# A change to a kernel

A Trainium2 kernel in raw Bass. Each change is traced through the code before it is run; then its result is given, and at the end why.

## The inputs

From the reference program:

~~~python
kernel_name = 'mk_decoder_preln_d1_seqx_r8_85ac7c'
~~~

The reference program's inputs, by name, type and shape:

~~~text
x: float32 [4, 256, 128]
ctx_1024: float32 [4, 1601, 128]
mask_Bx1xSxS2_ff0: float32 [4, 1, 256, 1601]
L0_attn_w_qkv: float32 [3072, 128]
L0_attn_w_proj: float32 [128, 1024]
L0_attn_b_proj: float32 [128]
L0_xattn_wo_w: float32 [128, 128]
L0_xattn_wo_b: float32 [128]
L0_ffn_Wgate: float32 [128, 8]
L0_ffn_bgate: float32 [8]
L0_ffn_W1: float32 [8, 128, 256]
L0_ffn_b1: float32 [8, 256]
L0_ffn_W2: float32 [8, 128, 256]
L0_ffn_b2: float32 [8, 256]
L0_ffn_Wg: float32 [8, 256, 256]
L0_ffn_bg: float32 [8, 256]
L0_ffn_Wl: float32 [8, 256, 256]
L0_ffn_bl: float32 [8, 256]
L0_ffn_W3: float32 [8, 256, 128]
L0_ffn_b3: float32 [8, 128]
~~~

## The kernel

This version passes the check below. Parts that the changes do not touch are left out, as marked.

~~~python
import concourse.bass as bass
from concourse import mybir
from contextlib import ExitStack
F32 = mybir.dt.float32
BF16 = mybir.dt.bfloat16
I16 = mybir.dt.int16
U32 = mybir.dt.uint32
ALU = mybir.AluOpType
ACT = mybir.ActivationFunctionType
AX = mybir.AxisListType
RMAX = bass.bass_isa.ReduceOp.max
B, S, D = 4, 256, 128
T = B * S
NT = T // 128
S2 = 1601
KT = (S2 + 127) // 128
KFULL = S2 // 128
KTAIL = S2 - KFULL * 128
H, DH = 16, 64
HP = H // 2
XD = D // H
HG = H // 4
NE, FF = 8, 256
NG = 2 * HG
FXP = 4096.0
NUDGE = 1.0 + 2.0 ** -22
LN_EPS = 1e-5
LOWEST = -3.0e38
MAGIC = 1.5 * 2.0 ** 23
OUT_TILES = ((0, S // 128), (S // 128, NT))
FFN_TILES = ((0, NT - S // 128), (NT - S // 128, NT))
PRODUCTS = ((0, 0), (1, 0), (2, 0), (0, 1), (1, 1), (0, 2), (1, 2))
KROWS = 8 * 7
SHIFT = KROWS
SROWS = KROWS + 3
BURST = 12
GROUPS = B * HG
STEPS = KT * GROUPS
PAIRS = STEPS
CHUNK = 512
REST = S2 - 3 * CHUNK
LEAD = 22
SETTLED = 4
FINISH = (4, 7, 9)
def event_of(n):
    return 2 * (n // 3) + (n % 3 == 2)
EVENTS = event_of(2 * STEPS - 1) + 1
def halves(e):
    return (3 * (e // 2) + 2,) if e % 2 else (3 * (e // 2), 3 * (e // 2) + 1)
def pairs_at(e):
    return range(LEAD + 3 * e // 4, LEAD + 3 * (e + 1) // 4)
def maxima_after(p):
    s, late = divmod(p - (KT - 1) - SETTLED, KT)
    return s if late == 0 and 0 <= s < GROUPS else None
def finish_at(e):
    for b in range(B - 1):
        late = e - event_of(2 * KT * HG * (b + 1) - 1)
        if late in FINISH:
            return b, FINISH.index(late)
    return None
def slot_table():
    order = []
    def pair_of_chunks(p):
        if p < PAIRS:
            order.append(("chunks", p))
        if maxima_after(p) is not None:
            order.append(("maxima", maxima_after(p)))
    for p in range(LEAD):
        pair_of_chunks(p)
    for e in range(EVENTS):
        for p in pairs_at(e):
            pair_of_chunks(p)
        if finish_at(e):
            order.append(("finish",) + finish_at(e))
    order += [("finish", B - 1, piece) for piece in range(3)]
    return {key: n for n, key in enumerate(order)}
SLOT = slot_table()
QUERIES_AT = KT + SETTLED - 1
X2_AT = event_of(2 * (KT * (GROUPS - 2) + KT - 2))
class Chain:
    def __init__(self, eng, sem):
        self.eng, self.sem, self.base, self.n = eng, sem, 0, 0
    def step(self, ins):
        self.n += 1
        ins.then_inc(self.sem, 1)
        self.eng.wait_ge(self.sem, self.base + self.n)
    def later(self, ins):
        self.n += 1
        ins.then_inc(self.sem, 1)
    def join(self):
        self.eng.wait_ge(self.sem, self.base + self.n)
    def repetition(self, start, i, steps):
        self.base, self.n = start + i * steps, 0
    def after(self, start, repetitions, steps):
        assert self.n == steps, (self.n, steps)
        self.base, self.n = start + repetitions * steps, 0
def wait(eng, semaphore, value):
    if not isinstance(value, int) or value > 0:
        eng.wait_ge(semaphore, value)
def settle(eng, tally, i):
    if not isinstance(i, int):
        eng.sem_inc(tally, 1)
def batch_of(hp, b, steps):
    n = b + steps
    return (hp, n) if 0 <= n < B else (hp + 1, n - B) if n >= B else (hp - 1, n + B)
def repeat(eng, count, body):
    body(0)
    with eng.Fori(1, count - 1) as i:
        body(i)
    body(count - 1)
def decoder_layer(nc, x, ctx_in, mask, w_qkv, w_proj, b_proj, wo_w, wo_b, Wgate, bgate,
                  W1, b1, W2, b2, Wg, bg, Wl, bl, W3, b3, out):
    stack = ExitStack()
    with stack:
        def sb(name, shape, dt=F32):
            return stack.enter_context(nc.sbuf_tensor(name, shape, dt))
        def sem(name):
            return stack.enter_context(nc.semaphore(name))
        ident = sb("ident", [128, 128])
        x_in = sb("x_in", [128, NT, D])
        x1 = sb("x1", [128, NT, D])
        acc = x_in
        xn = sb("xn", [128, NT, D])
        xnT = sb("xnT", [128, T])
        stats = sb("stats", [128, NT, 6])
        meanvar = sb("meanvar", [128, NT, 2])
        var_eps = sb("var_eps", [128, NT])
# ... lines 128 to 166 left out
        mask_sb = sb("mask_sb", [128, 2, S2])
        v_nat = mask_sb[:, :, :].rearrange("p t k -> p (t k)")[:, 0:KT * D].rearrange("p (t d) -> p t d", t=KT)
        v_next = sb("v_next", [128, KT, D])
        VW = XD + 1
        v_aug = sb("v_aug", [128, KT, H * VW + 32 - VW])
        wpT = sb("wpT", [128, HP, D])
        region_k = sb("region_k", [128, 8 * S2])
# ... lines 174 to 177 left out
        at = 0
        def cut(region, size):
            nonlocal at
            at += size
            return region[:, at - size:at]
        qf = cut(region_p, T)
        kf = cut(region_p, T)
# ... lines 185 to 195 left out
        pT = cut(region_p, 2 * 3 * CHUNK).rearrange("p (u c) -> p u c", u=2)
        v_odd = cut(region_p, KT * (H * VW + 32 - VW)).rearrange("p (t c) -> p t c", t=KT)
        xoT = cut(region_p, HG * S).rearrange("p (g q) -> p g q", g=HG)
        cnat = cut(region_p, 2 * D).rearrange("p (t d) -> p t d", t=2)
# ... lines 200 to 213 left out
        region_g = sb("region_g", [128, HP * T])
        oT = region_g[:, :].rearrange("p (h t) -> p h t", h=HP)
        at = 0
        w1_sb = cut(region_g, 2 * FF).rearrange("p (u f) -> p u f", u=2)
# ... lines 218 to 224 left out
        pair = [stack.enter_context(nc.psum_tensor(f"pair{i}", [128, 1024], F32)) for i in range(4)]
        st_bank = (pair[2][:, 0:512], pair[2][:, 512:1024], pair[3][:, 0:512])
        def qkv_home(hp, c):
            return pair[(2, 0, 1)[c]] if isinstance(hp, int) and hp == 0 else pair[2]
        kimg = nc.dram_tensor("kimg", (B, 128, HP, S2), BF16, kind="Internal").ap()
# ... lines 230 to 247 left out
        dve_step = sem("dve_step")
# ... lines 249 to 277 left out
        proj_mm = sem("proj_mm")
        x1_made = sem("x1_made")
        qpads_made = sem("qpads_made")
        qhigh_made = sem("qhigh_made")
# ... lines 282 to 288 left out
        slot_done = sem("slot_done")
# ... lines 290 to 322 left out
        CTX_ORDER = (2, 3, 0, 1)
        ctx_home = (v_nat, v_next, v_nat, v_next)
        def ctx_load(eng, b, home, signal):
            eng.dma_start(home[:, 0:KFULL, :],
                          ctx_in[b, 0:KFULL * 128, :].rearrange("(t p) d -> p t d", p=128)).then_inc(signal, 16)
            eng.dma_start(home[0:KTAIL, KFULL, :], ctx_in[b, KFULL * 128:S2, :]).then_inc(signal, 16)
        def expert_load(sp, e, u):
            sp.dma_start(w1_sb[:, u, :], W1[e]).then_inc(wexp_loaded[u], 16)
            sp.dma_start(w2_sb[:, u, :], W2[e]).then_inc(wexp_loaded[u], 16)
            sp.dma_start(wg_sb[:, u, :, :], Wg[e].rearrange("(k p) f -> p k f", p=128)).then_inc(wexp_loaded[u], 16)
            sp.dma_start(wl_sb[:, u, :, :], Wl[e].rearrange("(k p) f -> p k f", p=128)).then_inc(wexp_loaded[u], 16)
            sp.dma_start(w3_sb[:, u, :, :], W3[e].rearrange("(k p) f -> p k f", p=128)).then_inc(wexp_loaded[u], 16)
# ... lines 335 to 351 left out
            def weights_load(hp):
                sp.wait_ge(w_T, hp)
                sp.dma_start(wnat[:, :, :], w_rows[bass.ds(hp * 128, 128), :, :]).then_inc(wnat_loaded, 16)
            def image_store(k):
                sp.wait_ge(kparts_made, k + 1)
                for p, (i, j) in enumerate(PRODUCTS):
                    for a in range(2):
                        sp.dma_start(kimg[CTX_ORDER[k], 64 * a + 8 * p:64 * a + 8 * p + 8, :, :].rearrange("d h k -> h d k"),
                                     kparts[64 * a:64 * a + 64, k % 2, j, :]).then_inc(kimg_written[k % 2], 16)
# ... lines 361 to 366 left out
            def ones_load(u):
                for a in range(2):
                    sp.dma_start(kstack[64 * a + SHIFT:64 * a + SROWS, u, :, :],
                                 ones.unsqueeze(1).broadcast_to([SROWS - SHIFT, HP, S2])).then_inc(ones_loaded, 16)
# ... lines 371 to 379 left out
            def shift_load(s):
                b, g = divmod(s, HG)
                sp.wait_ge(slot_done, SLOT["maxima", s] + 1)
                for a in range(2):
                    sp.dma_start(qstack[b][64 * a + SHIFT:64 * a + SROWS, 2 * g:2 * g + 2, :].rearrange("i j q -> i (j q)"),
                                 nmT[12 * a:12 * a + 12, s % 2, :]).then_inc(shift_loaded, 16)
# ... lines 386 to 398 left out
        def _(pool):
# ... lines 400 to 410 left out
            def split(parts, rest, src, signal):
                for i in range(3):
                    if i < 2:
                        chain.step(pool.tensor_copy(parts[:, i, :], src))
                        chain.step(pool.tensor_tensor(rest, src, parts[:, i, :], ALU.subtract))
                        src = rest
                    else:
                        pool.tensor_copy(parts[:, i, :], src).then_inc(signal, 1)
            def move_values(nat, home, signal):
                for rows, tiles in ((128, slice(0, KFULL)), (KTAIL, slice(KFULL, KT))):
                    dst = home[0:rows, tiles, 0:H * VW].rearrange("p t (h c) -> p t h c", h=H)
                    src = nat[0:rows, tiles, :].rearrange("p t (h c) -> p t h c", h=H)
                    pool.tensor_copy(dst[:, :, :, 0:XD], src).then_inc(signal, 1)
            for k, b in enumerate(CTX_ORDER):
                pool.wait_ge(ctxT_made, 2 * k + 2)
                if k >= 2:
                    pool.wait_ge(kimg_written[k % 2], 224)
                split(kparts[:, k % 2, :, :], ctxT[:, k, :], ctxT[:, k, :], kparts_made)
            move_values(v_nat, v_aug, v_moved)
            pool.wait_ge(v_moved, 2)
            def keys_load(b):
                for a in range(2):
                    pool.dma_start(kstack[64 * a:64 * a + KROWS, b % 2, :, :],
                                   kimg[b, 64 * a:64 * a + KROWS, :, :]).then_inc(keys_loaded[b % 2], 16)
            def probe_load(u, slot):
                pool.dma_start(mask_sb[:, slot, :], mask_tiles[u // 2, u % 2]).then_inc(probe_loaded[slot], 16)
            probe_load(0, 0)
            probe_load(NT - 1, 1)
            for k in range(2):
                pool.wait_ge(kimg_written[k], 448)
            keys_load(0)
            keys_load(1)
            for u in range(1, NT - 1):
                pool.wait_ge(probe_made, u)
                probe_load(u, 0)
            def mask_load(b):
                for t in range(2):
                    pool.dma_start(masks[b % 2][:, t, :], mask_tiles[b, t]).then_inc(mask_loaded[t], 16)
            pool.wait_ge(probe_made, NT)
            mask_load(0)
            pool.wait_ge(o_made, B * HP)
            pool.memset(qnat_0.rearrange("p t h (a r) -> p (t h) a r", a=2)[:, :, :, KROWS:64], 0.0).then_inc(qpads_made, 1)
            pool.wait_ge(proj_mm, 2)
            pool.memset(qnat_123.rearrange("p t h (a r) -> p (t h) a r", a=2)[:, :, :, KROWS:64], 0.0).then_inc(qpads_made, 1)
            pool.wait_ge(any_made, 1)
            pool.partition_all_reduce(mask_flag[:, :], mask_any[:, :], 128, RMAX).then_inc(flag_made, 1)
            def mask_clamp(b, t):
                pool.wait_ge(mask_loaded[t], 16 * (b + 1))
                tile = masks[b % 2][:, t, :]
                pool.tensor_scalar(tile, tile, LOWEST, None, ALU.max).then_inc(mclamp_made, 1)
            def split_maxima(s):
                pool.wait_ge(nmax_made, s + 1)
                if s >= 2:
                    pool.wait_ge(slot_done, SLOT["maxima", s - 2] + 1)
                part = nparts[:, s % 2, :].rearrange("p (a i r) -> p a i r", a=2, i=3)
                src, rest = (home[:, s % 2, :].rearrange("p (a r) -> p a r", a=2) for home in (nmax, nrest))
                chain.step(pool.tensor_copy(part[:, :, 0, :], src))
                chain.step(pool.tensor_tensor(rest, src, part[:, :, 0, :], ALU.subtract))
                chain.step(pool.tensor_copy(part[:, :, 1, :], rest))
                chain.step(pool.tensor_tensor(rest, rest, part[:, :, 1, :], ALU.subtract))
                pool.tensor_copy(part[:, :, 2, :], rest).then_inc(nparts_made, 1)
            for t in range(2):
                mask_clamp(0, t)
            pool.wait_ge(xn_made, 3)
            xn_later = xn[:, 2:NT, :].rearrange("p t (h a d) -> p (t h) a d", a=2, d=XD)
            qn_later = qnat_123.rearrange("p t h (a r) -> p (t h) a r", a=2)
            def rows_of(p):
                return qn_later[:, :, :, 8 * p:8 * p + 8]
            chain.step(pool.tensor_copy(rows_of(0), xn_later))
            chain.step(pool.tensor_tensor(xn_later, xn_later, rows_of(0), ALU.subtract))
            pool.tensor_copy(rows_of(3), rows_of(0)).then_inc(qnat_made[1], 1)
            pool.tensor_copy(rows_of(5), rows_of(0)).then_inc(qnat_made[1], 1)
            chain.step(pool.tensor_copy(rows_of(1), xn_later))
            chain.step(pool.tensor_tensor(xn_later, xn_later, rows_of(1), ALU.subtract))
            pool.tensor_copy(rows_of(4), rows_of(1)).then_inc(qnat_made[1], 1)
            pool.tensor_copy(rows_of(6), rows_of(1)).then_inc(qnat_made[1], 1)
            pool.tensor_copy(rows_of(2), xn_later).then_inc(qnat_made[1], 1)
            split_maxima(0)
            pool.wait_ge(x1_made, 2)
            mask_load(1)
            pool.memset(v_odd, 1.0).then_inc(v_odd_set, 1)
            pool.wait_ge(v_odd_set, 1)
            pool.wait_ge(ctx_loaded[1], 64)
            for s in range(1, GROUPS):
                split_maxima(s)
                b, g = divmod(s, HG)
                if 1 <= b < B - 1 and g == 0:
                    pool.wait_ge(st_mm, event_of(2 * KT * HG * b - 1) + 1)
                    keys_load(b + 1)
                    mask_load(b + 1)
                if b + 1 < B and g in (1, 2):
                    mask_clamp(b + 1, g - 1)
                if b + 1 < B and g == 2:
                    if b:
                        pool.wait_ge(v_loaded, 32 * b)
                        pool.wait_ge(xpv_mm, KT * HG * b)
                    move_values(v_next, v_heads[(b + 1) % 2], v_moved)
                    if b + 2 < B:
                        pool.wait_ge(v_moved, 2 * (b + 2))
                        ctx_load(pool, b + 2, v_next, v_loaded)
        @block.tensor
        def _(pe):
            pe.wait_ge(ident_made, 1)
            pe.wait_ge(wproj_loaded, 16)
            wproj_nat = x1[:, :, :].rearrange("p t d -> p (t d)")
            for n in range(HP):
                last = pe.transpose(pair[3][:, n * 128:(n + 1) * 128], wproj_nat[:, n * 128:(n + 1) * 128], ident[:, :])
            last.then_inc(wproj_T, 1)
            def ctx_transposes(k, pairs):
                pe.wait_ge(ctx_loaded[k % 2], 32 * (k // 2 + 1))
                for half, tiles in enumerate((range(0, 8), range(8, KT))):
                    if k:
                        pe.wait_ge(ctxT_made, 2 * k + half)
                        pe.wait_ge(qkv_rounded, 3 + min(k + 1, 3))
                    for t in tiles:
                        rows = 128 if t < KFULL else KTAIL
                        c = (t % 8) * 128
                        last = pe.transpose(pair[pairs[half]][:, c:c + rows], ctx_home[k][0:rows, t, :], ident[0:rows, 0:rows])
                    last.then_inc(ctx_T, 1)
            def xn_transposes(n, home, tiles):
                pe.wait_ge(xn_made, n)
                for i, t in enumerate(range(*tiles)):
                    last = pe.transpose(home[:, i * 128:(i + 1) * 128], xn[:, t, :], ident[:, :])
                last.then_inc(xn_T, 1)
            ctx_transposes(0, (0, 1))
            xn_transposes(1, pair[2], (0, NT))
            pe.wait_ge(wpT_made, 1)
# ... lines 538 to 540 left out
            def weights_T(hp):
                pe.wait_ge(wnat_loaded, 16 * (hp + 1))
                if isinstance(hp, int) and hp == 0:
                    pe.wait_ge(smallT_made, 2)
                for c in range(3):
                    last = pe.transpose(pair[3][:, c * 128:(c + 1) * 128], wnat[:, c, :], ident[:, :])
                last.then_inc(w_T, 1)
# ... lines 548 to 560 left out
            def project_v(hp):
                if not (isinstance(hp, int) and hp == 0):
                    pe.wait_ge(qkv_rounded, 3 * hp + 2)
                if isinstance(hp, int) and hp == 1:
                    pe.wait_ge(ctxT_made, 4)
                for t in range(NT):
                    last = pe.matmul(qkv_home(hp, 2)[:, t * 128:(t + 1) * 128], xnT[:, t * 128:(t + 1) * 128],
                                     wT[:, 256:384], start=True, stop=True)
                last.then_inc(qkv_mm, 1)
            def dots(hp, b):
                s = B * hp + b
                if b == 0:
                    pe.wait_ge(qkv_made, 3 * hp + 2)
                wait(pe, dots_rounded, s)
                for h in range(2):
                    rows = slice(64 * h, 64 * h + 64)
                    for t in range(2):
                        last = pe.matmul(pair[0][:, h * 512 + t * 256:h * 512 + (t + 1) * 256],
                                         qf[rows, b * S + t * 128:b * S + (t + 1) * 128],
                                         kf[rows, b * S:(b + 1) * S], start=True, stop=True)
                last.then_inc(dots_mm, 1)
            def attn_transposes(hp, b):
                s = B * hp + b
                pe.wait_ge(attn_made, s + 1)
                wait(pe, attnT_made, s)
                for h in range(2):
                    for t in range(2):
                        for k in range(2):
                            c = h * 512 + k * 256 + t * 128
                            a = (2 * h + t) * 256 + k * 128
                            last = pe.transpose(pair[1][:, c:c + 128], attn[:, b % 2, a:a + 128], ident[:, :])
                last.then_inc(attn_T, 1)
            def attn_values(hp, b):
                s = B * hp + b
                if b == 0:
                    pe.wait_ge(qkv_made, 3 * hp + 3)
                pe.wait_ge(attnT_made, s + 1)
                wait(pe, o_rounded, s)
                for k in range(2):
                    for h in range(2):
                        last = pe.matmul(pair[3][64 * h:64 * h + 64, 512:768], vf[:, 2 * b + k, 64 * h:64 * h + 64],
                                         attnT[:, h * 512 + k * 256:h * 512 + (k + 1) * 256],
                                         start=(k == 0), stop=(k == 1))
                last.then_inc(pv_mm, 1)
            weights_T(0)
            project_qk(0, 0)
            pe.wait_ge(ctxT_made, 2)
            project_qk(0, 1)
            project_v(0)
            dots(0, 0)
            dots(0, 1)
            def head_pair(hp):
                first, last = (isinstance(hp, int) and hp == end for end in (0, HP - 1))
                for b in range(B):
                    if b == 0 and not last:
                        weights_T(hp + 1)
                    if b == 2 and not last:
                        project_v(hp + 1)
                        attn_values(hp, 1)
                    if b + 2 < B or not last:
                        dots(*batch_of(hp, b, 2))
                    if b < 2 and not last:
                        project_qk(hp + 1, b)
                    if (b or not first) and (b != 2 or last):
                        attn_values(*batch_of(hp, b, -1))
                    attn_transposes(hp, b)
                    if first and b:
                        ctx_transposes(b, (2, 2))
            repeat(pe, HP, head_pair)
            attn_values(HP - 1, B - 1)
            def queries_T(b, home):
                if b == 0:
                    pe.wait_ge(qnat_made[0], 5)
                    pe.wait_ge(qpads_made, 1)
                else:
                    pe.wait_ge(qnat_made[1], 5)
                    pe.wait_ge(qpads_made, 2)
                wait(pe, qstack_made, b - 1)
                for t in range(2):
                    for h in range(HP):
                        c = h * S + t * 128
                        last = pe.transpose(home[:, :].bitcast(BF16)[:, c:c + 128],
                                            qnat_0[:, t, h, :] if b == 0 else qnat_123[:, 2 * (b - 1) + t, h, :], identb[:, :])
                last.then_inc(q_T, 1)
            pe.wait_ge(o_made, B * HP)
            for c, tiles in enumerate(OUT_TILES):
                for i, t in enumerate(range(*tiles)):
                    if c and t == NT - 1:
                        queries_T(0, pair[2])
                    for n in range(HP):
                        last = pe.matmul(pair[1 - c][:, i * 128:(i + 1) * 128], oT[:, n, t * 128:(t + 1) * 128],
                                         wpT[:, n, :], start=(n == 0), stop=(n == HP - 1))
                last.then_inc(proj_mm, 1)
            def burst(bank):
                for _ in range(BURST):
                    pe.matmul(bank.rearrange("k (j q) -> k j q", j=4), identb[:, :],
                              identb[:, :].unsqueeze(1).broadcast_to([128, 4, 128]), start=True, stop=True)
            def chunks(p, masked):
                n, (s, c), home = SLOT["chunks", p], divmod(p, KT), pair[SLOT["chunks", p] % 2]
                b, g = divmod(s, HG)
                if g == 0 and c == 0:
                    pe.wait_ge(keys_loaded[b % 2], 32 * (b // 2 + 1))
                    pe.wait_ge(qstack_made, b + 1)
                    if masked:
                        pe.wait_ge(mclamp_made, 2 * b + 2)
                wait(pe, slot_done, n - 1)
                def one(a, r, at, k0, size):
                    j, q = divmod(r, 2)
                    out_ = home[:, a * 512 + at:a * 512 + at + size]
                    last = pe.matmul(out_, qstack[b][64 * a:64 * a + KROWS, 2 * g + j, q * 128:(q + 1) * 128],
                                     kstack[64 * a:64 * a + KROWS, b % 2, 2 * g + j, k0:k0 + size], start=True, stop=True)
                    if masked:
                        last = pe.matmul(out_, ident[:, :], masks[b % 2][:, q, k0:k0 + size], start=False, stop=True,
                                         skip_group_check=True)
                    return last
                if c < KT - 1:
                    for a in range(2):
                        last = one(a, c // 3, 0, c % 3 * CHUNK, CHUNK)
                else:
                    for r in range(4):
                        for a in range(2):
                            last = one(a, r, r * REST, 3 * CHUNK, REST)
                last.then_inc(slot_full, 1)
            def maxima_T(s):
                n = SLOT["maxima", s]
                pe.wait_ge(nparts_made, s + 1)
                wait(pe, slot_done, n - 1)
                pe.transpose(pair[n % 2][:, :].bitcast(BF16)[0:24, 0:128], nparts[:, s % 2, :], identb[:, :]).then_inc(slot_full, 1)
            def pair_of_chunks(p, masked):
                if p < PAIRS:
                    chunks(p, masked)
                if maxima_after(p) is not None:
                    maxima_T(maxima_after(p))
            def tile_scores(e, masked):
                wait(pe, expt_made, e - 1)
                for n in halves(e):
                    s, t = divmod(n // 2, KT)
                    if t == 0:
                        if s == 0:
                            pe.wait_ge(ones_loaded, 64)
                        pe.wait_ge(shift_loaded, 32 * (s + 1))
                for j in range(2):
                    for n in halves(e):
                        (s, t), a = divmod(n // 2, KT), n % 2
                        b, g = divmod(s, HG)
                        rows = 128 if t < KFULL else KTAIL
# ... lines 707 to 717 left out
            def tile_values(m):
                s, t = divmod(m, KT)
                b, g = divmod(s, HG)
                rows = 128 if t < KFULL else KTAIL
# ... lines 722 to 726 left out
                for j in range(2):
                    for a in range(2):
                        n, h = 2 * m + a, 2 * a + j
                        c, k = VW * (HP * a + 2 * g + j), n % 3 * CHUNK + j * S
                        last = pe.matmul(pair[3][32 * h:32 * h + 32, 512 + s % 2 * S:512 + (s % 2 + 1) * S],
                                         v_heads[b % 2][0:rows, t, c:c + 32], pT[0:rows, n // 3 % 2, k:k + S],
                                         start=(t == 0), stop=(t == KT - 1))
                last.then_inc(xpv_mm, 1)
            def finish_tiles(b, piece, home):
                n = SLOT["finish", b, piece]
                wait(pe, slot_done, n - 1)
                if piece == 0:
                    pe.wait_ge(xoT_made, HG * (b + 1))
                    for t in range(2):
                        for g in range(HG):
                            last = pe.transpose(home[:, t * 512 + g * 128:t * 512 + (g + 1) * 128],
                                                xoT[:, g, t * 128:(t + 1) * 128], ident[:, :])
                    last.then_inc(slot_full, 1)
                elif piece == 1:
                    pe.wait_ge(slot_done, SLOT["finish", b, 0] + 1)
                    for t in range(2):
                        last = pe.transpose(home[:, t * 128:(t + 1) * 128], cnat[:, t, :], ident[:, :])
                    last.then_inc(slot_full, 1)
                else:
                    pe.wait_ge(slot_done, SLOT["finish", b, 1] + 1)
                    for t in range(2):
                        last = pe.matmul(home[:, t * 128:(t + 1) * 128], cT[:, t * 128:(t + 1) * 128], woT[:, :],
                                         start=True, stop=True)
                    last.then_inc(slot_full, 1)
            def cross_attention(masked):
                for p in range(LEAD):
                    pair_of_chunks(p, masked)
                    if p == QUERIES_AT:
                        for b in range(1, B):
                            queries_T(b, pair[2 + (b + 1) % 2])
                pe.wait_ge(qstack_made, B)
                burst(st_bank[2])
                tile_scores(0, masked)
                for e in range(EVENTS + 1):
                    if e + 1 < EVENTS:
                        tile_scores(e + 1, masked)
                    for m in range(STEPS):
                        if event_of(2 * m + 1) == e - 1:
                            tile_values(m)
                    if e < EVENTS:
                        for p in pairs_at(e):
                            pair_of_chunks(p, masked)
                        if finish_at(e):
                            b, piece = finish_at(e)
                            finish_tiles(b, piece, pair[SLOT["finish", b, piece] % 2])
                    if e == X2_AT + 4:
                        pe.wait_ge(slot_done, SLOT["maxima", GROUPS - 1] + 1)
                        xn_transposes(4, pair[0], FFN_TILES[0])
            pe.wait_ge(x1_made, 2)
            pe.wait_ge(flag_made, 1)
            flag = pe.value_load(mask_flag[0:1, :].bitcast(U32))
            with pe.If(flag == 0):
                cross_attention(False)
            with pe.Else():
                cross_attention(True)
            def up(m, f, u, c, r):
                if c == 0 and f == 0:
                    pe.wait_ge(wexp_loaded[u], 80 * (r + 1))
                wait(pe, z_made, 2 * m + f - 1)
                for n, w in enumerate((w1_sb, w2_sb)):
                    last = pe.matmul(pair[f][:, n * 512:(n + 1) * 512], w[:, u, f * 128:(f + 1) * 128],
                                     xnT[:, c * 512:(c + 1) * 512], start=True, stop=True)
                last.then_inc(up_mm, 1)
            def gate_linear(m, half, u, c):
                pe.wait_ge(z_made, 2 * m + 2)
                wait(pe, ogl_made, 2 * m + half)
                for n, w in enumerate((wg_sb, wl_sb)):
                    for f in range(2):
                        last = pe.matmul(pair[2][:, n * 512:(n + 1) * 512], w[:, u, f, half * 128:(half + 1) * 128],
                                         zed[:, c, f, :], start=(f == 0), stop=(f == 1))
                last.then_inc(gl_mm, 1)
            def down(m, u, c):
                pe.wait_ge(ogl_made, 2 * m + 2)
                wait(pe, y_added, m - 1)
                for t in range(4):
                    for f in range(2):
                        last = pe.matmul(pair[3][:, c * 512 + t * 128:c * 512 + (t + 1) * 128],
                                         ogl[:, c, f, t * 128:(t + 1) * 128], w3_sb[:, u, f, :],
                                         start=(f == 0), stop=(f == 1))
                last.then_inc(y_mm, 1)
            finish_tiles(B - 1, 0, pair[2])
            pe.wait_ge(xnT_made, 2)
            up(0, 0, 0, 0, 0)
            finish_tiles(B - 1, 1, pair[3][:, 0:256])
            finish_tiles(B - 1, 2, pair[3][:, 256:512])
            up(0, 1, 0, 0, 0)
            xn_transposes(5, pair[2], FFN_TILES[1])
            pe.wait_ge(xnT_made, 3)
            for t in range(NT):
                last = pe.matmul(pair[3][:, t * NE:(t + 1) * NE], xnT[:, t * 128:(t + 1) * 128], wgate[:, :],
                                 start=True, stop=True)
            last.then_inc(gate_mm, 1)
            def weights_transposes():
                pe.wait_ge(comb_made, 1)
                pe.wait_ge(z_made, 4 * NE - 1)
                for t in range(NT):
                    last = pe.transpose(pair[0][0:NE, t * 128:(t + 1) * 128], comb[:, :, t], ident[:, :])
                last.then_inc(comb_T, 1)
            def down_bias():
                pe.wait_ge(combT_made, 1)
                for t in range(NT):
                    last = pe.matmul(pair[1][:, t * 128:(t + 1) * 128], combT[:, t, :], b3_sb[:, :], start=True, stop=True)
                last.then_inc(b3_mm, 1)
# ... lines 835 to 853 left out
        def _(act):
            act.wait_ge(wproj_T, 1)
            act.activation(wpT[:, :, :].rearrange("p h d -> p (h d)"), pair[3][:, :], ACT.Copy).then_inc(wpT_made, 1)
            def ctx_move(k, pairs):
                for half, size in enumerate((1024, S2 - 1024)):
                    act.wait_ge(ctx_T, 2 * k + half + 1)
                    act.activation(ctxT[:, k, half * 1024:half * 1024 + size], pair[pairs[half]][:, 0:size],
                                   ACT.Copy).then_inc(ctxT_made, 1)
            def std_of(n, tiles=(0, NT)):
                act.wait_ge(var_made, n)
                act.activation(std[:, slice(*tiles)], var_eps[:, slice(*tiles)], ACT.Sqrt).then_inc(std_made, 1)
            def xn_move(n, home, src):
                act.wait_ge(xn_T, n)
                act.activation(home, src, ACT.Copy).then_inc(xnT_made, 1)
# ... lines 868 to 873 left out
            def weights_move(hp):
                act.wait_ge(w_T, hp + 1)
                wait(act, qkv_mm, 3 * hp)
                act.activation(wT[:, :], pair[3][:, 0:384], ACT.Copy).then_inc(wT_made, 1)
            def round_qkv(hp, c):
                act.wait_ge(qkv_mm, 3 * hp + c + 1)
                wait(act, qkv_made, 3 * hp + c - 2)
                act.activation(qkv16[:, c, :], qkv_home(hp, c)[:, :], ACT.Copy, scale=FXP * NUDGE, bias=-0.5).then_inc(qkv_rounded, 1)
            def round_dots(hp, b):
                s = B * hp + b
                act.wait_ge(dots_mm, s + 1)
                wait(act, dots_made, s - 1)
                act.activation(dot16[:, b % 2, :], pair[0][:, :], ACT.Copy,
                               scale=NUDGE * DH ** -0.5 / FXP, bias=-0.5).then_inc(dots_rounded, 1)
            def exps(hp, b):
                s = B * hp + b
                act.wait_ge(dots_made, s + 1)
                wait(act, attn_T, s - 1)
                for k in range(4):
                    last = act.activation(expd[:, b % 2, k * 256:(k + 1) * 256], dotf[:, b % 2, k * 256:(k + 1) * 256],
                                          ACT.Exp, scale=1.0 / FXP, accum_out=esum[:, b % 2, k:k + 1])
                last.then_inc(exp_made, 1)
            def attn_move(hp, b):
                s = B * hp + b
                act.wait_ge(attn_T, s + 1)
                wait(act, pv_mm, s)
                act.activation(attnT, pair[1][:, :], ACT.Copy).then_inc(attnT_made, 1)
            def mask_probe(u, slot):
                act.wait_ge(probe_loaded[slot], 16 * (u + 1) if slot == 0 else 16)
                column = mask_hi[:, u:u + 1] if isinstance(u, int) else mask_hi[:, bass.ds(u, 1)]
                act.activation(mask_sb[:, slot, :], mask_sb[:, slot, :], ACT.Abs, accum_out=column).then_inc(probe_made, 1)
# ... lines 905 to 931 left out
            def queries_move(b):
                if b == 2:
                    act.wait_ge(ones_loaded, 64)
                act.wait_ge(q_T, b + 1)
                home = pair[2 + (b + 1) % 2 if b else 2]
                act.activation(qstack[b], home[:, :].bitcast(BF16).rearrange("p (h q) -> p h q", h=HP), ACT.Copy).then_inc(qstack_made, 1)
            def rows_of(p):
                return qnat_0.rearrange("p t h (a r) -> p (t h) a r", a=2)[:, :, :, 8 * p:8 * p + 8]
# ... lines 940 to 951 left out
            def tile_exp(e):
                first, last = halves(e)[0], halves(e)[-1]
                rows = 128 if first // 2 % KT < KFULL or last // 2 % KT < KFULL else KTAIL
                k, size = first % 3 * CHUNK, CHUNK * (last + 1 - first)
                act.wait_ge(st_mm, e + 1)
                wait(act, xpv_mm, (last - 6) // 2 + 1)
                home = pair[2] if e % 2 == 0 else st_bank[2]
                act.activation(pT[0:rows, first // 3 % 2, k:k + size], home[0:rows, 0:size], ACT.Exp).then_inc(expt_made, 1)
            def group_move(s):
                act.wait_ge(xpv_mm, KT * (s + 1))
                if s >= HG:
                    act.wait_ge(slot_full, SLOT["finish", s // HG - 1, 0] + 1)
                act.activation(xoT[:, s % HG, :], pair[3][:, 512 + s % 2 * S:512 + (s % 2 + 1) * S], ACT.Copy).then_inc(xoT_made, 1)
            for e in range(EVENTS):
                tile_exp(e)
                for s in range(GROUPS - 1):
                    if e == event_of(2 * KT * (s + 1) - 1) + 1:
                        group_move(s)
                if e == X2_AT:
# ... lines 971 to 973 left out
            def up_bias(m, f, e):
                wait(act, z_made, 2 * m + f - 1)
                act.wait_ge(up_mm, 2 * m + f + 1)
                bias = bias_T[:, bass.ds(2 * e + f, 1)]
                settle(act, act_tally, m)
                act.activation(x1s[:, f, :], pair[f][:, 0:512], ACT.Identity,
                               bias=bias).then_inc(x1s_made, 1)
            def gate_silu(m, half, e):
                wait(act, ogl_made, 2 * m + half - 1)
                act.wait_ge(gl_mm, 2 * m + half + 1)
                bias = bias_T[:, bass.ds(32 + 2 * e + half, 1)]
                settle(act, act_tally, m)
                act.activation(silu[:, half, :], pair[2][:, 0:512], ACT.Silu,
                               bias=bias).then_inc(silu_made, 1)
# ... lines 988 to 1011 left out
        def _(dve):
            chain = Chain(dve, dve_step)
            def layer_norm(n, src, tiles=(0, NT)):
# ... lines 1015 to 1029 left out
                last.then_inc(xn_made, 1)
            def truncate(out_, floor16):
                return dve.scalar_tensor_tensor(out_, floor16, 0.0, floor16, ALU.is_lt, ALU.add)
            dve.wait_ge(x_loaded, 16)
            layer_norm(1, x_in)
            dve.wait_ge(small_loaded, 16 * 11)
            chain.step(dve.tensor_scalar(bproj_fx[:, :], bproj_bc[:, :], FXP * NUDGE, -0.5, ALU.mult, ALU.add))
            def make_qkv(hp, c):
                dve.wait_ge(qkv_rounded, 3 * hp + c + 1)
                if c < 2:
                    wait(dve, dots_mm, B * hp)
                else:
                    wait(dve, pv_mm, B * hp)
                home = (qf, kf, vf)[c]
                src = qkv16[:, c, :] if c < 2 else qkv16[:, c, :].rearrange("p (t e) -> p t e", t=NT)
                truncate(home, src).then_inc(qkv_made, 1)
            def make_dots(hp, b):
                s = B * hp + b
                dve.wait_ge(dots_rounded, s + 1)
                wait(dve, exp_made, s - 1)
                truncate(dotf[:, b % 2, :], dot16[:, b % 2, :]).then_inc(dots_made, 1)
            def make_attn(hp, b):
                s = B * hp + b
                dve.wait_ge(exp_made, s + 1)
                chain.step(dve.tensor_scalar(esum4k[:, :], esum[:, b % 2, :], 1.0 / (FXP * NUDGE), None, ALU.mult))
                chain.step(dve.reciprocal(rnorm[:, :], esum4k[:, :]))
                for k in range(4):
                    last = dve.tensor_scalar(attn_h[:, b % 2, k * 256:(k + 1) * 256], expd[:, b % 2, k * 256:(k + 1) * 256],
                                             rnorm[:, k:k + 1], -0.5, ALU.mult, ALU.add)
                chain.step(last)
                dve.tensor_scalar(attn[:, b % 2, :], attn_h[:, b % 2, :], MAGIC, MAGIC, ALU.add,
                                  ALU.subtract).then_inc(attn_made, 1)
            def make_o(hp, b):
                s = B * hp + b
                wait(dve, o_made, s)
                dve.wait_ge(pv_mm, s + 1)
                dve.tensor_scalar(o16[:, :], pair[3][:, 512:768], NUDGE / FXP, -0.5, ALU.mult, ALU.add).then_inc(o_rounded, 1)
                dve.wait_ge(o_rounded, s + 1)
                home = oT[:, hp, b * S:(b + 1) * S] if isinstance(hp, int) else \
                    region_g[:, bass.ds(hp * T + b * S, S)]
                truncate(home, o16[:, :]).then_inc(o_made, 1)
            for c in range(3):
                make_qkv(0, c)
            make_dots(0, 0)
            start, steps = chain.base + chain.n, 3 * B
            def head_pair(hp):
                chain.repetition(start, hp, steps)
                first, last = (isinstance(hp, int) and hp == end for end in (0, HP - 1))
                for b in range(B):
                    if b + 1 < B or not last:
                        make_dots(*batch_of(hp, b, 1))
                    make_attn(hp, b)
                    if b == 1 and not last:
                        make_qkv(hp + 1, 0)
                    if b or not first:
                        make_o(*batch_of(hp, b, -1))
                    if b == 1 and not last:
                        make_qkv(hp + 1, 1)
                    if b == 0 and not first:
                        make_qkv(hp, 2)
            repeat(dve, HP, head_pair)
            chain.after(start, HP, steps)
            make_o(HP - 1, B - 1)
            def attention_out(c):
                tiles = slice(*OUT_TILES[c])
                tokens = slice(128 * tiles.start, 128 * tiles.stop)
                count, size = tiles.stop - tiles.start, tokens.stop - tokens.start
                floor16 = qkv16[:, 0, tokens].rearrange("p (t d) -> p t d", t=count)
                dve.wait_ge(proj_mm, c + 1)
                chain.step(dve.scalar_tensor_tensor(floor16, pair[1 - c][:, 0:size].rearrange("p (t d) -> p t d", t=count),
                                                    NUDGE, bproj_fx[:, :].unsqueeze(1).broadcast_to([128, count, D]),
                                                    ALU.mult, ALU.add))
                chain.step(truncate(xn[:, tiles, :], floor16))
                dve.scalar_tensor_tensor(x1[:, tiles, :], xn[:, tiles, :], 1.0 / FXP, x_in[:, tiles, :], ALU.mult,
                                         ALU.add).then_inc(x1_made, 1)
                dve.wait_ge(x1_made, c + 1)
                layer_norm(2 + c, x1, OUT_TILES[c])
                if c:
                    return
                xn_0 = xn[:, tiles, :].rearrange("p t (h a d) -> p (t h) a d", a=2, d=XD)
                def rows_of(p):
                    return qnat_0.rearrange("p t h (a r) -> p (t h) a r", a=2)[:, :, :, 8 * p:8 * p + 8]
                dve.wait_ge(xn_made, 2)
                dve.tensor_copy(rows_of(0), xn_0).then_inc(qhigh_made, 1)
                dve.wait_ge(qhigh_made, 1)
                chain.step(dve.tensor_tensor(xn_0, xn_0, rows_of(0), ALU.subtract))
                dve.tensor_copy(rows_of(1), xn_0).then_inc(qmid_made, 1)
                dve.wait_ge(qmid_made, 1)
                chain.step(dve.tensor_tensor(xn_0, xn_0, rows_of(1), ALU.subtract))
                dve.tensor_copy(rows_of(2), xn_0).then_inc(qnat_made[0], 1)
            dve.wait_ge(probe_made, NT)
            dve.tensor_reduce(mask_any[:, :], mask_hi[:, :], AX.X, ALU.max,
                              apply_absolute_value=True).then_inc(any_made, 1)
            attention_out(0)
            attention_out(1)
            def chunk_maxima(p):
                n, (s, c) = SLOT["chunks", p], divmod(p, KT)
                if c == 0:
                    wait(dve, nmax_made, s - 1)
                both = pair[n % 2][:, :].rearrange("p (a k) -> p a k", a=2)
                units = smax[:, s % 2, :, :].rearrange("p (a r) c -> p a r c", a=2)
                dve.wait_ge(slot_full, n + 1)
                if c < KT - 1:
                    dve.tensor_reduce(units[:, :, c // 3, c % 3], both, AX.X, ALU.max).then_inc(slot_done, 1)
                else:
                    dve.tensor_reduce(units[:, :, :, 3], both[:, :, 0:4 * REST].rearrange("p a (r k) -> p a r k", r=4),
                                      AX.X, ALU.max).then_inc(slot_done, 1)
                    dve.wait_ge(slot_done, n + 1)
                    wait(dve, nparts_made, s - 1)
                    dve.tensor_reduce(nmax[:, s % 2, :], smax[:, s % 2, :, :], AX.X, ALU.max, negate=True).then_inc(nmax_made, 1)
            def maxima_move(s):
                n = SLOT["maxima", s]
                wait(dve, shift_loaded, 32 * (s - 1))
                dve.wait_ge(slot_full, n + 1)
                dve.tensor_copy(nmT[:, s % 2, :], pair[n % 2][:, :].bitcast(BF16)[0:24, 0:128]).then_inc(slot_done, 1)
            def pair_of_chunks(p):
                if p < PAIRS:
                    chunk_maxima(p)
                if maxima_after(p) is not None:
                    maxima_move(maxima_after(p))
            def finish_tiles(b, piece, home):
                n = SLOT["finish", b, piece]
                if piece == 0:
                    dve.wait_ge(slot_full, n + 1)
                    heads = home[:, :].rearrange("p (t h c) -> p t h c", t=2, h=H)
                    chain.step(dve.reciprocal(rsum_x[:, :, :], heads[:, :, :, XD]))
                    dve.tensor_tensor(cnat.rearrange("p t (h c) -> p t h c", h=H), heads[:, :, :, 0:XD],
                                      rsum_x[:, :, :].unsqueeze(3).broadcast_to([128, 2, H, XD]), ALU.mult).then_inc(slot_done, 1)
                elif piece == 1:
                    dve.wait_ge(slot_full, n + 1)
                    dve.tensor_copy(cT, home[:, 0:S]).then_inc(slot_done, 1)
                else:
                    dve.wait_ge(slot_full, n + 1)
                    wait(dve, x2_made, b)
                    dve.tensor_tensor(xo2, home[:, 0:S].rearrange("p (t d) -> p t d", t=2),
                                      wob_bc[:, :].unsqueeze(1).broadcast_to([128, 2, D]), ALU.add).then_inc(slot_done, 1)
                    dve.wait_ge(slot_done, n + 1)
                    dve.scalar_tensor_tensor(acc[:, 2 * b:2 * b + 2, :], xo2, 0.0, x1[:, 2 * b:2 * b + 2, :], ALU.max,
                                             ALU.add).then_inc(x2_made, 1)
            for p in range(LEAD):
                pair_of_chunks(p)
            for e in range(EVENTS):
                for p in pairs_at(e):
                    pair_of_chunks(p)
                if finish_at(e):
                    b, piece = finish_at(e)
                    finish_tiles(b, piece, pair[SLOT["finish", b, piece] % 2])
                if e == X2_AT:
                    dve.wait_ge(x2_made, B - 1)
                    layer_norm(4, acc, FFN_TILES[0])
            def zed_of(m, f, e, c):
                dve.wait_ge(x1s_made, 2 * m + f + 1)
                wait(dve, gl_mm, 2 * m - 2)
                dve.scalar_tensor_tensor(zed[:, c, f, :], pair[f][:, 512:1024], bias_T[:, bass.ds(16 + 2 * e + f, 1)],
                                         x1s[:, f, :], ALU.add, ALU.mult).then_inc(z_made, 1)
            def ogl_of(m, half, e, c):
                dve.wait_ge(silu_made, 2 * m + half + 1)
                wait(dve, y_mm, m - 1)
                dve.scalar_tensor_tensor(ogl[:, c, half, :], pair[2][:, 512:1024], bias_T[:, bass.ds(48 + 2 * e + half, 1)],
                                         silu[:, half, :], ALU.add, ALU.mult).then_inc(ogl_made, 1)
            def add_expert(m, e, c):
                dve.wait_ge(y_mm, m + 1)
                wait(dve, y_added, m - 1)
                weight = comb[:, :, :].rearrange("p e t -> p (e t)")
                for t in range(4):
                    last = dve.scalar_tensor_tensor(acc[:, 4 * c + t, :], pair[3][:, c * 512 + t * 128:c * 512 + (t + 1) * 128],
                                                    weight[:, bass.ds(e * NT + 4 * c + t, 1)], acc[:, 4 * c + t, :],
                                                    ALU.mult, ALU.add)
                last.then_inc(y_added, 1)
            finish_tiles(B - 1, 0, pair[2])
            zed_of(0, 0, 0, 0)
            finish_tiles(B - 1, 1, pair[3][:, 0:256])
            finish_tiles(B - 1, 2, pair[3][:, 256:512])
            dve.wait_ge(x2_made, B)
            layer_norm(5, acc, FFN_TILES[1])
            zed_of(0, 1, 0, 0)
            dve.wait_ge(gate_mm, 1)
            chain.step(dve.tensor_tensor(gate[:, :, :], pair[3][:, 0:NT * NE].rearrange("p (t e) -> p t e", t=NT),
                                         bgate_bc[:, :].unsqueeze(1).broadcast_to([128, NT, NE]), ALU.add))
            for t in range(NT):
                last = dve.max(gtop[:, t, :], gate[:, t, :])
            chain.step(last)
            dve.tensor_tensor(gw[:, :, 0], gtop[:, :, 1], gtop[:, :, 0], ALU.subtract).then_inc(gdiff_made, 1)
            for t in range(NT):
                last = dve.max_index(gidx[:, t, :], gtop[:, t, :], gate[:, t, :])
            chain.step(last)
            chain.step(dve.tensor_copy(gidf[:, :, :], gidx[:, :, :]))
            dve.wait_ge(gexp_made, 1)
            chain.step(dve.tensor_scalar(gw[:, :, 2], gw[:, :, 1], 1.0, None, ALU.add))
            chain.step(dve.reciprocal(gw[:, :, 3], gw[:, :, 2]))
            chain.step(dve.tensor_tensor(gw[:, :, 2], gw[:, :, 1], gw[:, :, 3], ALU.mult))
# ... lines 1221 to 1250 left out
_INS = ['x', 'ctx_1024', 'mask_Bx1xSxS2_ff0', 'L0_attn_w_qkv', 'L0_attn_w_proj', 'L0_attn_b_proj',
        'L0_xattn_wo_w', 'L0_xattn_wo_b', 'L0_ffn_Wgate', 'L0_ffn_bgate', 'L0_ffn_W1', 'L0_ffn_b1',
        'L0_ffn_W2', 'L0_ffn_b2', 'L0_ffn_Wg', 'L0_ffn_bg', 'L0_ffn_Wl', 'L0_ffn_bl', 'L0_ffn_W3', 'L0_ffn_b3']
def kernel(**inputs):
# ... lines 1255 to 1260 left out
    for name in _INS:
        a = _np.ascontiguousarray(inputs[name])
        arrays[f"in_{name}"] = a
        args.append(nc.dram_tensor(f"in_{name}", a.shape, _mybir.dt.from_np(a.dtype), kind="ExternalInput").ap())
    out = nc.dram_tensor("out", (4, 256, 128), _mybir.dt.float32, kind="ExternalOutput").ap()
# ... lines 1266 to 1269 left out
~~~

## The check

Each version is built for the chip and then run in the instruction-level simulator with its race detector on. The run must end, and the outputs must be finite and agree with the reference within bounds. A version can fail by a data race, a semaphore race, a deadlock, NaN or inf, wrong values, a read of memory that it has not written, or a refusal by the build. The simulator fills memory that was never written with NaN and refuses most reads of bytes that still belong to an earlier tile.

## Change 1, to the kernel above

~~~diff
--- before.py
+++ after.py
@@ -75,7 +75,7 @@
     order += [("finish", B - 1, piece) for piece in range(3)]
     return {key: n for n, key in enumerate(order)}
 SLOT = slot_table()
-QUERIES_AT = KT + SETTLED - 1
+QUERIES_AT = LEAD - 1
 X2_AT = event_of(2 * (KT * (GROUPS - 2) + KT - 2))
 class Chain:
     def __init__(self, eng, sem):
@@ -471,6 +471,7 @@
                 pool.tensor_copy(part[:, :, 2, :], rest).then_inc(nparts_made, 1)
             for t in range(2):
                 mask_clamp(0, t)
+            split_maxima(0)
             pool.wait_ge(xn_made, 3)
             xn_later = xn[:, 2:NT, :].rearrange("p t (h a d) -> p (t h) a d", a=2, d=XD)
             qn_later = qnat_123.rearrange("p t h (a r) -> p (t h) a r", a=2)
@@ -485,7 +486,6 @@
             pool.tensor_copy(rows_of(4), rows_of(1)).then_inc(qnat_made[1], 1)
             pool.tensor_copy(rows_of(6), rows_of(1)).then_inc(qnat_made[1], 1)
             pool.tensor_copy(rows_of(2), xn_later).then_inc(qnat_made[1], 1)
-            split_maxima(0)
             pool.wait_ge(x1_made, 2)
             mask_load(1)
             pool.memset(v_odd, 1.0).then_inc(v_odd_set, 1)
@@ -648,7 +648,7 @@
                     if c and t == NT - 1:
                         queries_T(0, pair[2])
                     for n in range(HP):
-                        last = pe.matmul(pair[1 - c][:, i * 128:(i + 1) * 128], oT[:, n, t * 128:(t + 1) * 128],
+                        last = pe.matmul(pair[1 + 2 * c][:, i * 128:(i + 1) * 128], oT[:, n, t * 128:(t + 1) * 128],
                                          wpT[:, n, :], start=(n == 0), stop=(n == HP - 1))
                 last.then_inc(proj_mm, 1)
             def burst(bank):
@@ -777,7 +777,7 @@
                     if e == X2_AT + 4:
                         pe.wait_ge(slot_done, SLOT["maxima", GROUPS - 1] + 1)
                         xn_transposes(4, pair[0], FFN_TILES[0])
-            pe.wait_ge(x1_made, 2)
+            pe.wait_ge(x1_made, 1)
             pe.wait_ge(flag_made, 1)
             flag = pe.value_load(mask_flag[0:1, :].bitcast(U32))
             with pe.If(flag == 0):
@@ -1096,7 +1096,7 @@
                 count, size = tiles.stop - tiles.start, tokens.stop - tokens.start
                 floor16 = qkv16[:, 0, tokens].rearrange("p (t d) -> p t d", t=count)
                 dve.wait_ge(proj_mm, c + 1)
-                chain.step(dve.scalar_tensor_tensor(floor16, pair[1 - c][:, 0:size].rearrange("p (t d) -> p t d", t=count),
+                chain.step(dve.scalar_tensor_tensor(floor16, pair[1 + 2 * c][:, 0:size].rearrange("p (t d) -> p t d", t=count),
                                                     NUDGE, bproj_fx[:, :].unsqueeze(1).broadcast_to([128, count, D]),
                                                     ALU.mult, ALU.add))
                 chain.step(truncate(xn[:, tiles, :], floor16))
@@ -1121,7 +1121,6 @@
             dve.tensor_reduce(mask_any[:, :], mask_hi[:, :], AX.X, ALU.max,
                               apply_absolute_value=True).then_inc(any_made, 1)
             attention_out(0)
-            attention_out(1)
             def chunk_maxima(p):
                 n, (s, c) = SLOT["chunks", p], divmod(p, KT)
                 if c == 0:
@@ -1168,6 +1167,8 @@
                                              ALU.add).then_inc(x2_made, 1)
             for p in range(LEAD):
                 pair_of_chunks(p)
+                if p == KT - 1:
+                    attention_out(1)
             for e in range(EVENTS):
                 for p in pairs_at(e):
                     pair_of_chunks(p)
~~~

### Trace

1. The hunks:
 - `QUERIES_AT` goes from `KT + SETTLED - 1` = 16 to `LEAD - 1` = 21 (PE; `queries_T(1..3)`, pair[2], pair[3]).
 - Pool's `split_maxima(0)` moves ahead of `wait_ge(xn_made, 3)` (nmax, nrest, nparts, nparts_made).
 - PE's second output projection moves from pair[0] to pair[3]; the first stays in pair[1].
 - PE waits for `x1_made` 1 instead of 2 before cross attention.
 - DVE reads the second projection from pair[3].
 - `attention_out(1)` moves on DVE to after `pair_of_chunks(12)`.

2. Constants: KT = 13, KTAIL = 65, GROUPS = 16, LEAD = 22. `maxima_after(16)` = 0, and group 1 follows at p = 29. Chunks 0..16 take slots 0..16, maxima 0 takes slot 17, chunks 17..21 take slots 18..22. `SLOT` does not depend on QUERIES_AT, so slot numbering is unchanged.

3. Is pair[3] free for the projection? c = 1 covers t = 2..7, i = 0..5, columns 0..767. The last earlier reader of 512:768 is `make_o(7, 3)`, whose read signals o_rounded; DVE waits for it and then signals o_made. PE's `pe.wait_ge(o_made, B * HP)` closes that overlap. Columns 0:384 were last read by `weights_move`, before the final head pair's values could exist. Each 128-column matmul stays inside one bank, and reader and writer use the same index `1 + 2 * c`.

4. Does a later PE write hit pair[3] before DVE reads it? The first is `queries_T(2, pair[3])` at p = 21. By then PE has passed chunk slot 22, which waits for slot_done 21. DVE reaches slot 13 only after `attention_out(1)`, whose PSUM read is a `chain.step` that waits for completion. `qnat_made[1]` ≥ 5, downstream of xn_made 3, orders it again. `burst(st_bank[2])` comes after qstack_made 4.

5. Does x1_made 1 suffice for the chunks? Slot 0 writes pair[0], where no projection now lands; its old dots were rounded before the attention chain finished. Slot 1 writes pair[1]; DVE's read in `attention_out(0)` is a completed chain step before `x1_made` 1. Slot 2 needs slot_done 1, slot 3 needs slot_done 2, and so on. No PSUM bank is shared while DVE reads pair[3].

6. Does the moved DVE block deadlock with PE? DVE at slots 0..12 needs slot_full 1..13. PE's chunk 0 needs keys_loaded, qstack_made 1 and, when masked, mclamp_made 2. Pool issues the clamps before the moved `split_maxima(0)`. PE can issue slots 13 and 14 (slot_done 12 and 13), then slot 15 needs 14 and pauses for DVE. DVE needs proj_mm 2, incremented by PE before the branch. No cycle appears between PE and DVE.

7. Pool: `split_maxima(0)` needs nmax_made 1, given by `chunk_maxima(12)`, ahead of `attention_out(1)`. That reduction waits on nparts_made −1, skipped. Pool then waits for xn_made 3, which DVE supplies without Pool. PE's `maxima_T(0)` at p = 16 finds nparts_made 1 already reachable. Had the split stayed behind the query split it would only have been later.

8. ACT is the remaining link: `layer_norm(3)` uses a standard deviation from ACT, while chunk 0 needs `queries_move(0)`. If ACT's third `std_of` stood before `queries_move(0)`, DVE would wait on PE, PE on ACT and ACT on DVE. Those ACT lines are left out (940 to 951), as is part of layer_norm, so the order is not visible. The printed lines establish that proj_mm 2 follows `queries_T(0)` on PE, so the query work becomes ready first; nothing printed shows the cycle.

9. Queries at 21: b = 1 uses pair[2], and qstack_made 1 was met at chunk 0. b = 2 waits for 1 and uses pair[3]; b = 3 waits for 2 before reusing pair[2]. Lead chunks belong to groups 0 and 1, both batch 0, so later qstack[1..3] harms none of them. `shift_load(0)` writes rows 56..58 of qstack[0] after slot 17; chunk reads use rows 0..55, and qstack_made 1 precedes it through slot_full and slot_done.

10. SBUF overlap: `attention_out(1)` writes qkv16, xn and x1. Pool's `mask_load(1)` and `memset(v_odd)` still follow `pool.wait_ge(x1_made, 2)`. qstack[0] was already filled without waiting for x1_made 2. Homes of smax, nmax and nparts are left out, so aliasing with the norm's buffers cannot be checked. The `Chain` counts simply follow the new DVE program order; no loop with fixed repetition steps contains the block.

11. All traced orders hold. The riskiest new access is the pair[3] projection, closed against reuse by `qnat_made[1]` and slot_done. The residual risk is the unseen ACT order, which would give a hang. The forecast is a pass.

Verdict before the run: it passes the check (chance of passing: 77 in 100).

### Result

The version passed the check.

## Why change 1 passed

A near version failed with a data race:

~~~text
PsumBankConflict: PSUM bank conflict (core 0): PE WRITE(pair0) and the earlier DVE READ(pair0) both use PSUM bank 0, partitions 0-31, and nothing orders them: the earlier instruction is DVE instruction #403 and engine PE is only synchronized with DVE instructions through #401.
[cut]
~~~

From that version to this one:

~~~diff
--- before.py
+++ after.py
@@ -472,4 +472,5 @@
             for t in range(2):
                 mask_clamp(0, t)
+            split_maxima(0)
             pool.wait_ge(xn_made, 3)
             xn_later = xn[:, 2:NT, :].rearrange("p t (h a d) -> p (t h) a d", a=2, d=XD)
@@ -486,5 +487,4 @@
             pool.tensor_copy(rows_of(6), rows_of(1)).then_inc(qnat_made[1], 1)
             pool.tensor_copy(rows_of(2), xn_later).then_inc(qnat_made[1], 1)
-            split_maxima(0)
             pool.wait_ge(x1_made, 2)
             mask_load(1)
@@ -649,5 +649,5 @@
                         queries_T(0, pair[2])
                     for n in range(HP):
-                        last = pe.matmul(pair[1 - c][:, i * 128:(i + 1) * 128], oT[:, n, t * 128:(t + 1) * 128],
+                        last = pe.matmul(pair[1 + 2 * c][:, i * 128:(i + 1) * 128], oT[:, n, t * 128:(t + 1) * 128],
                                          wpT[:, n, :], start=(n == 0), stop=(n == HP - 1))
                 last.then_inc(proj_mm, 1)
@@ -778,4 +778,5 @@
                         pe.wait_ge(slot_done, SLOT["maxima", GROUPS - 1] + 1)
                         xn_transposes(4, pair[0], FFN_TILES[0])
+            pe.wait_ge(x1_made, 1)
             pe.wait_ge(flag_made, 1)
             flag = pe.value_load(mask_flag[0:1, :].bitcast(U32))
@@ -1096,5 +1097,5 @@
                 floor16 = qkv16[:, 0, tokens].rearrange("p (t d) -> p t d", t=count)
                 dve.wait_ge(proj_mm, c + 1)
-                chain.step(dve.scalar_tensor_tensor(floor16, pair[1 - c][:, 0:size].rearrange("p (t d) -> p t d", t=count),
+                chain.step(dve.scalar_tensor_tensor(floor16, pair[1 + 2 * c][:, 0:size].rearrange("p (t d) -> p t d", t=count),
                                                     NUDGE, bproj_fx[:, :].unsqueeze(1).broadcast_to([128, count, D]),
                                                     ALU.mult, ALU.add))
~~~

The place most likely to break is the projection's PSUM home. DVE now runs `attention_out(1)` after `pair_of_chunks(12)`, while `chunks` and `chunk_maxima` keep alternating between pair[0] and pair[1]. The result holds because both sides use `pair[1 + 2 * c]`, which puts the second projection in pair[3]. No chunk slot touches that pair. Its next printed PE write, `queries_T(2, pair[3])`, first waits for `qnat_made[1]`, which Pool raises only after `xn_made` 3.

The near version kept `pair[1 - c]`, so pair[0] for c = 1. Slot 14 writes pair[0] after `wait(pe, slot_done, n - 1)`, that is slot_done 13. Chunk 12's first reduction raises that count, before DVE reads the projection. This fits the message: #401 is likely that reduction, then comes the `nmax` reduction, and #403 is likely the projection read, which nothing orders before slot 14's write. The same slots show a second harm: chunk 0 would already have overwritten the projection in pair[0].

The deciding rule is from the PSUM page and the message: two engines on one bank and quadrant need an order between them. The original kernel also used `pair[1 - c]`, but `pe.wait_ge(x1_made, 2)` held every chunk until both projections were read.

On a chip. No chip run of this version is shown, and a pass in the simulator leaves that open.

The trace in hindsight. The forecast was right. Steps 4 and 5 decided it: pair[3] carries no chunk slot, and its next PE write waits for `slot_done` 21 and `qnat_made[1]` 5. Step 6's counts, slots 13 and 14 issued and slot 15 held at 14, stand on recount. Step 8 rested on left-out ACT lines, and step 10 on left-out buffer homes; the pass shows that neither gave a hang or a reported race in the simulator. The trace did not work out that slot 14 would have met an unfinished read had pair[0] been kept.

When a PSUM read is moved in between the slots of a two-pair rotation, check that its pair is outside the rotation, or that no earlier slot overwrites its data and that a count the next writer waits for is raised after the moved read and not before it.
